# A change to a kernel

A Trainium2 kernel in raw Bass. Each change is traced through the code before it is run; then its result is given, and at the end why.

## The inputs

The reference program's inputs, by name, type and shape:

~~~text
x: float32 [3125, 64]
src: int32 [53125]
dst: int32 [53125]
edge_attr_16: float32 [53125, 16]
L0_gnn_W1: float32 [64, 64]
L0_gnn_b1: float32 [64]
L0_gnn_W2: float32 [64, 64]
L0_gnn_b2: float32 [64]
L0_gnn_gamma: float32 [64]
L0_gnn_beta: float32 [64]
L1_gnn_W1: float32 [64, 256]
L1_gnn_b1: float32 [256]
L1_gnn_W2: float32 [256, 256]
L1_gnn_b2: float32 [256]
L1_gnn_W3: float32 [256, 64]
L1_gnn_b3: float32 [64]
L2_gnn_enc_W: float32 [64, 64]
L2_gnn_enc_b: float32 [64]
L2_gnn_msg_W1: float32 [3, 144, 64]
L2_gnn_msg_b1: float32 [3, 64]
L2_gnn_msg_W2: float32 [3, 64, 64]
L2_gnn_msg_b2: float32 [3, 64]
L2_gnn_gru_Wih: float32 [3, 64, 192]
L2_gnn_gru_Whh: float32 [3, 64, 192]
L2_gnn_gru_bih: float32 [3, 192]
L2_gnn_gru_bhh: float32 [3, 192]
L2_gnn_ro_W1: float32 [64, 64]
L2_gnn_ro_b1: float32 [64]
L2_gnn_ro_W2: float32 [64, 64]
L2_gnn_ro_b2: float32 [64]
L3_gnn_W1: float32 [64, 64]
L3_gnn_a_src1: float32 [64]
L3_gnn_a_dst1: float32 [64]
L3_gnn_b1: float32 [64]
L3_gnn_W2: float32 [64, 64]
L3_gnn_a_src2: float32 [64]
L3_gnn_a_dst2: float32 [64]
L3_gnn_b2: float32 [64]
~~~

## The kernel

This version passes the check below. Parts that the changes do not touch are left out, as marked.

~~~python
from contextlib import ExitStack
import concourse.bass as bass
from concourse import mybir
F32 = mybir.dt.float32
I32 = mybir.dt.int32
I16 = mybir.dt.int16
BF16 = mybir.dt.bfloat16
ALU = mybir.AluOpType
ACT = mybir.ActivationFunctionType
AX = mybir.AxisListType
P = 128
N, E, D = 3125, 53125, 64
NT = -(-N // P)
NP = NT * P
COLS, GROUPS = 8, 4
SPAN = COLS * GROUPS
L = -(-E // P)
L = -(-L // SPAN) * SPAN
EP = P * L
NG = L // COLS
TRIPS = L // SPAN
RING, QRING, ERING = 8, 4, 4
W = D + 1
WG = D + 2
# ... lines 25 to 31 left out
NLAYER = 3
# ... lines 33 to 52 left out
def is_filled(name):
    return not any(u in name for u in UNFILLED)
def wave(phase):
    names = [name for name, _ in PHASES[phase]]
    return [(names[k], step - k) for step in range(NC + len(names) - 1) for k in reversed(range(len(names)))
            if 0 <= step - k < NC]
# ... lines 59 to 67 left out
class Pass:
    def __init__(self, k, hot, width=D, fed=(0, 0, 0, 0), lent=(0, 0, 0, 0)):
        self.k, self.hot, self.width, self.u, self.fed, self.lent = k, hot, width, sum(hot), fed, lent
        self.banks = -(-self.u // 2)
    def mine(self, q):
        return TILES[q][self.fed[q]:len(TILES[q]) - self.lent[q]]
    def theirs(self, q):
        return TILES[q][len(TILES[q]) - self.lent[q]:]
    def cold(self, j):
        return COLS - self.hot[j]
    def places(self):
        out, n = [], 0
        for h in sorted(set(self.hot), reverse=True):
            js = [j for j in range(GROUPS) if self.hot[j] == h]
            out.append((h, js, n))
            n += h * len(js)
        return out
# ... lines 85 to 95 stand in the diff
GATHERED = []
_seen = [0] * RING
for _k in range(len(PASSES)):
    for _g in range(NG):
        _s = (_k * NG + _g) % RING
# ... lines 101 to 107 stand in the diff
COUNTED = [range(n * 5, n * 5 + 5) for n in range(5)]
FIRST_AT = 9
def slot_of(k, g):
    return (k * NG + g) % RING
def stores_before(k, g):
    return (k * NG + g) // RING
def tiles(c):
    return range(c * CH // P, min(NT, (c + 1) * CH // P))
def cols(c):
    return slice(c * CH, min(NP, (c + 1) * CH))
# ... lines 118 to 128 left out
def build(nc, a, out):
    with ExitStack() as ctx:
        ctx.enter_context(nc.allow_non_contiguous_dma(reason="a few columns of one value per partition"))
        def sb(name, shape, dt=F32):
            return ctx.enter_context(nc.sbuf_tensor(name, shape, dt))
        def sem(name):
            return ctx.enter_context(nc.semaphore(name))
        def dram(name, shape, dt=F32):
            return nc.dram_tensor(name, shape, dt, kind="Internal").ap()
        tab = [dram(f"tab{k}", (NP, WG if k >= 5 else D)) for k in range(7)]
        qtab = [dram(f"qtab{l}", (NP, D)) for l in range(NLAYER)]
        adtab = [dram(f"adtab{l}", (NP, 2)) for l in range(2)]
        q_at_start = dram("q_at_start", (EP, D))
        ad_at_start = dram("ad_at_start", (EP, 2))
# ... lines 143 to 149 stand in the diff
        PLACE = {0: 0, 2: 1, 3: 2, 4: 3, 5: 4, 7: 5, 6: 6, 1: 7}
        FM = [big[:, PLACE[k] * NP:(PLACE[k] + 1) * NP] for k in range(8)]
        spans = sb("spans", [P, NP])
        src_i = sb("src_i", [P, L], I32)
        dst_f = sb("dst_f", [P, L + 1])
        same = sb("same", [P, L])
        pen = sb("pen", [P, L])
# ... lines 157 to 167 stand in the diff
        zero_row = sb("zero_row", [P, WG])
        opener = sb("opener", [P, 256 + 3 * WG], BF16)
        q_row = sb("q_row", [P, NLAYER, D])
# ... lines 171 to 173 left out
        node_i = sb("node_i", [P, NT], I32)
# ... lines 175 to 186 left out
        start_i = sb("start_i", [P, NT], I32)
        end_i = sb("end_i", [P, NT], I32)
        dst_first = sb("dst_first", [P, 1], I32)
        tail = sb("tail", [P, 2])
        tail_i = sb("tail_i", [P, 2], I32)
        row_i = sb("row_i", [P, 1], I32)
        beside_i = sb("beside_i", [P, 2], I32)
# ... lines 194 to 200 left out
        pair = sb("pair", [P, 2, 2, COLS])
        expo = sb("expo", [P, 2, 2, COLS])
        alpha = sb("alpha", [P, COLS])
        tails = sb("tails", [P, W + 2])
# ... lines 205 to 220 left out
        w_pq = sb("w_pq", [P, NLAYER, 2 * D])
        w_e = sb("w_e", [P, NLAYER * D])
        w_e_parts = sb("w_e_parts", [P, 3, NLAYER * D], BF16)
        w_e_mix = sb("w_e_mix", [P, NLAYER * D], BF16)
        node_minus = sb("node_minus", [P, NT])
        b_pq = sb("b_pq", [P, NLAYER, 2 * D])
        w_m2 = sb("w_m2", [W, NLAYER, D])
        w_rz = sb("w_rz", [P, NLAYER, P])
        w_n = sb("w_n", [P, NLAYER, P])
        b_z, b_r = sb("b_z", [P, NLAYER, 2]), sb("b_r", [P, NLAYER, 2])
        b_n = sb("b_n", [P, NLAYER, 2])
# ... lines 232 to 235 left out
            return FM[7].bitcast(BF16)[:, 0:NT * 3 * way.width].rearrange("p (t j) -> p t j", t=NT)
        beyond = big[:, 6 * NP:8 * NP]
        def hot_of(way):
# ... lines 239 to 265 stand in the diff
        hot_src_in, hot_src_made, hot_src_out = sem("hot_src_in"), sem("hot_src_made"), sem("hot_src_out")
        consts_made = sem("consts_made")
        zero_made, zeros_out = sem("zero_made"), sem("zeros_out")
        rows_ready, rows_in, rows_used = sem("rows_ready"), sem("rows_in"), sem("rows_used")
# ... lines 270 to 275 left out
        split_ready = sem("split_ready")
        src_hot_in = [sem(f"src_hot_in{s}") for s in range(2)]
        hot_ready, hot_used = sem("hot_ready"), sem("hot_used")
        hot_kept, hot_fed = ([sem(f"{name}{q}") for q in range(len(TILES))] for name in ("hot_kept", "hot_fed"))
        gap_made, lent_ready = sem("gap_made"), sem("lent_ready")
        ef_raw_in, ef_split, ef_mix_out = [sem(f"ef_raw_in{n}") for n in range(2)], sem("ef_split"), sem("ef_mix_out")
        w_e_split, w_e_in = sem("w_e_split"), sem("w_e_in")
        bank_done, evicted, parts_used = sem("bank_done"), sem("evicted"), sem("parts_used")
        gathered = [sem(f"gathered{s}") for s in range(RING)]
        slot_open = [sem(f"slot_open{s}") for s in range(RING)]
        q_in = [sem(f"q_in{s}") for s in range(QRING)]
        ef_in = [sem(f"ef_in{s}") for s in range(ERING)]
        edge_product, edge_added = sem("edge_product"), sem("edge_added")
# ... lines 289 to 364 left out
        def _(sp):
# ... lines 366 to 368 left out
            sp.dma_start(dst_i, dst_d[:, 0:L - 14]).then_inc(edges_in, 16)
            sp.dma_start(dst_tail, dst_d[:, L - 14:L]).then_inc(edges_in, 16)
            sp.dma_start(beside_i[1:P, 0:1], dst_d[0:P - 1, L - 1:L]).then_inc(edges_in, 16)
# ... lines 372 to 375 left out
            def load_sources(k, i):
                m, way = k * TRIPS + i, PASSES[k]
                if m >= 2:
                    sp.wait_ge(hot_ready, len(TILES) * (m - 1))
                    if lent_by(m - 2):
                        sp.wait_ge(lent_ready, lent_by(m - 2))
# ... lines 382 to 384 left out
            def load_edges(l, g):
                if g >= ERING:
                    sp.wait_ge(edge_product, l * NG + g - ERING + 1)
                sp.dma_start(ringE[:, g % ERING, :], ef_mix[:, g * COLS * P:(g + 1) * COLS * P]
                             ).then_inc(ef_in[g % ERING], 16)
            def load_starts(l, g):
                if g >= QRING:
                    sp.wait_ge(edge_summed, l * NG + g - QRING + 2)
                sp.dma_start(ringQ[:, g % QRING, :], q_g[:, g * COLS * D:(g + 1) * COLS * D]
                             ).then_inc(q_in[g % QRING], 16)
            def store_sums(k, g):
                w = PASSES[k].width
                sp.wait_ge(summed, k * NG + g + 1)
                sp.dma_start((sums_g if w == D else sums_wg)[:, g * COLS * w:(g + 1) * COLS * w], rows_of(k, g)
                             ).then_inc(slot_open[slot_of(k, g)], 16)
            def trip(k, i, l=None):
                if i == 0:
                    load_sources(k, 2)
                if i + 3 < TRIPS:
                    load_sources(k, i + 3)
                for j in range(GROUPS):
                    g = i * GROUPS + j
                    if l is not None:
                        if g + ERING < NG:
                            load_edges(l, g + ERING)
                        if g + QRING - 1 < NG and g:
                            load_starts(l, g + QRING - 1)
                    if k >= FIRST_FED and i + 2 < TRIPS:
                        feed_piece(k, i + 2, j)
                    store_sums(k, g)
                    if k == 0 and i + 2 < TRIPS:
# ... lines 416 to 422 stand in the diff
                    sp.wait_ge(bank_done, BANKS_BEFORE[k])
                elif q < len(TILES) - 1:
# ... lines 425 to 431 stand in the diff
            def next_sources(k):
                load_sources(k, 0)
                load_sources(k, 1)
            def load_features(n):
                if n >= 2:
                    sp.wait_ge(ef_split, n - 1)
                sp.dma_start(ef_raw[n % 2], ef_raw_d[:, n * EIGHTH:(n + 1) * EIGHTH]).then_inc(ef_raw_in[n % 2], 16)
            def store_features(n):
                sp.wait_ge(ef_split, n + 1)
                for k, (x, _) in enumerate(COMBOS):
                    sp.dma_start(ef_mix_d(k)[:, n * EIGHTH:(n + 1) * EIGHTH], ef_parts[:, x]).then_inc(ef_mix_out, 16)
# ... lines 443 to 446 left out
            for i in range(2):
                for q in range(len(TILES)):
# ... lines 449 to 452 left out
            sp.dma_start(first_d[0:NP].rearrange("(t p) o -> p (t o)", p=P), first[:]).then_inc(first_out, 16)
            sp.dma_start(first_d[NP:NP + 1], tail[P - 1:P, 1:2]).then_inc(first_out, 16)
            sp.wait_ge(first_out, 32)
            sp.dma_start(nxt[:], first_d[1:NP + 1].rearrange("(t p) o -> p (t o)", p=P)).then_inc(first_in, 16)
            row = first_d.rearrange("n o -> (n o)")
            sp.dma_start(FM[1], row[0:NP].partition_broadcast(P)).then_inc(first_in, 16)
            sp.dma_start(FM[6], row[1:NP + 1].partition_broadcast(P)).then_inc(first_in, 16)
            for i in range(FIRST_AT + 1, TRIPS):
# ... lines 461 to 463 left out
                sp.dma_start(w_e_mix[k * EF:(k + 1) * EF], w_e_parts[k * EF:(k + 1) * EF, y]).then_inc(w_e_in, 16)
            next_sources(1)
# ... lines 466 to 472 stand in the diff
                trip(1, i)
                if i < 8:
# ... lines 475 to 478 left out
            for l in range(NLAYER):
                next_sources(2 + l)
                for g in range(ERING):
                    load_edges(l, g)
                for c in range(NC):
                    sp.wait_ge(*done(f"pq{l}", c))
                    sp.dma_start(chunk_of(tab[2 + l], c), chunk(pq, c)).then_inc(table_out, 16)
# ... lines 486 to 491 stand in the diff
                for i in range(TRIPS):
                    trip(2 + l, i, l)
            for l in range(2):
                next_sources(5 + l)
                for c in range(NC):
                    sp.wait_ge(*done(f"gh{l}", c))
                    sp.dma_start(chunk_of(tab[5 + l], c), chunk(gN, c, WG)).then_inc(table_out, 16)
                    sp.dma_start(chunk_of(adtab[l], c), chunk(adN, c, 2)).then_inc(adtab_out, 16)
                feed_unit(5 + l, 0)
                sp.wait_ge(ad_scattered, 16 * NT * (l + 1))
                sp.dma_start(ad_e[:].rearrange("p l o -> p (l o)"), ad_g).then_inc(ad_in, 16)
                feed_unit(5 + l, 1)
                for i in range(TRIPS):
                    trip(5 + l, i)
            full = N // P
            for c in range(NC):
                sp.wait_ge(*done("l3_norm", c))
                t = range(tiles(c).start, min(tiles(c).stop, full))
                if len(t):
                    sp.dma_start(out[t.start * P:t.stop * P].rearrange("(t p) d -> p t d", p=P),
                                 yN[:, t.start:t.stop, 0:D]).then_inc(out_done, 16)
            sp.dma_start(out[full * P:N], yN[0:N - full * P, full, 0:D]).then_inc(out_done, 16)
            sp.wait_ge(out_done, 16 * (-(-full * P // CH) + 1))
        @block.gpsimd
        def _(pool):
# ... lines 517 to 525 left out
            def gather_group(k, g):
                way, s, j = PASSES[k], slot_of(k, g), g % GROUPS
                table = x_d if k == 0 else tab[k][:, :]
                if stores_before(k, g):
                    pool.wait_ge(slot_open[s], 16 * stores_before(k, g))
                    pool.wait_ge(summed, k * NG + g - RING + 2)
# ... lines 532 to 540 left out
            def gather_sums(k):
                for s in range(RING):
                    pool.wait_ge(slot_open[s], 16 * ((k + 1) * NG // RING + (s < (k + 1) * NG % RING)))
                source, width = (sums, D) if k < 5 else (sums_w, WG)
                for c in range(NC):
                    for t in tiles(c):
                        gather(gN[:, t, 0:width], source[:, :], end_i[:, t:t + 1]).then_inc(sums_in[c], 16)
# ... lines 548 to 557 left out
            pool.wait_ge(zeros_out, 16 * (NG + 3))
# ... lines 559 to 583 left out
        def _(act):
            def evict(k, i):
                way, m = PASSES[k], k * TRIPS + i
# ... lines 587 to 592 left out
                for b in range(way.banks):
                    n = min(2, way.u - 2 * b)
                    act.wait_ge(bank_done, BANKS_BEFORE[k] + i * way.banks + b + 1)
                    nc.scalar.copy(parts_of(way)[:, 2 * b:2 * b + n].rearrange("p u k d -> p u (k d)"),
                                   ps[:, b, :].rearrange("p (u x) -> p u x", u=2)[:, 0:n, 0:3 * way.width]
                                   ).then_inc(evicted, 1)
            gaps_made = [0]
            def make_lent(k, i, q):
                way, m = PASSES[k], k * TRIPS + i
# ... lines 602 to 608 stand in the diff
                    act.wait_ge(hot_used, (len(TILES) - 1) * (m - 1) + q + 1)
                else:
                    act.wait_ge(bank_done, BANKS_BEFORE[k] + i * way.banks)
# ... lines 612 to 618 left out
                ins.then_inc(lent_ready, 1)
            def zero_starts(g):
                act.dma_start(q_g[:, g * ZERO_W:(g + 1) * ZERO_W], zeros[:, 0:ZERO_W]).then_inc(zeros_out, 16)
            def clip(l, g):
                act.wait_ge(edge_summed, l * NG + g + 1)
                nc.scalar.activation(rows_of(2 + l, g), rows_of(2 + l, g), ACT.Relu).then_inc(clipped, 1)
            def weigh(l, g):
                act.wait_ge(gap_ready, l * NG + g + 1)
                nc.scalar.activation(expo[:, g % 2], pair[:, g % 2], ACT.Exp).then_inc(weighted, 1)
                act.wait_ge(weighted, (l * NG + g) * (COLS + 2) + 1)
                rows = rows_of(5 + l, g).rearrange("p (u d) -> p u d", d=WG)
                at = g * COLS + 1
                nc.scalar.copy(rows[:, :, 0], running_max[:, at:at + COLS]).then_inc(weighted, 1)
                for u in range(COLS):
                    nc.scalar.activation(rows[:, u, 1:WG], rows[:, u, 1:WG], ACT.Copy, scale=expo[:, g % 2, 1, u:u + 1]
                                         ).then_inc(weighted, 1)
            def act_pass(k):
                lent = any(PASSES[k].lent)
                if lent:
                    for i in range(2):
                        for q in range(len(TILES)):
                            make_lent(k, i, q)
                evict(k, 0)
                for i in range(TRIPS):
                    for j in range(GROUPS):
# ... lines 644 to 662 left out
            def bank(c, lo=0, hi=D):
                n = cols(c)
                return ps[lo:hi, c, 0:n.stop - n.start]
            def turn_to(array, rows=D):
                return lambda c, n: drain(array[0:rows, n], bank(c, 0, rows), ACT.Copy)
# ... lines 668 to 673 left out
            act.sem_inc(evicted, OPEN)
# ... lines 675 to 682 left out
            act.dma_start(ad_g, zeros).then_inc(zeros_out, 16)
            act.dma_start(sums[EP:EP + 1, :], zeros[0:1, 0:D]).then_inc(zeros_out, 16)
            act.dma_start(sums_w[EP:EP + 1, :], zeros[0:1, 0:WG]).then_inc(zeros_out, 16)
            act_pass(0)
            act.wait_ge(weights_in, 16 * len(weight_loads))
            for q in range(len(TILES)):
                act.wait_ge(hot_kept[q], 16 * TRIPS)
            run_wave("gin0", {
                "l0_T": turn_to(FM[0]),
                "l0_w1": lambda c, n: drain(FM[1][0:D, n], bank(c), ACT.Relu, c0[:, 0:1]),
                "l0_w2": lambda c, n: drain(FM[2][0:D, n], bank(c), ACT.Identity, c0[:, 1:2])})
# ... lines 694 to 701 left out
            run_wave("gin1", {
                "l1_T": turn_to(FM[0]),
                "l1_w1a": lambda c, n: drain(FM[1][:, n], bank(c, 0, P), ACT.Relu, c1[:, 0:1]),
                "l1_w1b": lambda c, n: drain(FM[2][:, n], bank(c, 0, P), ACT.Relu, c1[:, 1:2]),
                "l1_w2a": lambda c, n: drain(FM[3][:, n], bank(c, 0, P), ACT.Relu, c1[:, 2:3]),
                "l1_w2b": lambda c, n: drain(FM[4][:, n], bank(c, 0, P), ACT.Relu, c1[:, 3:4]),
                "l1_w3": lambda c, n: drain(FM[5][0:D, n], bank(c), ACT.Identity, c13[:]),
                "l1_std": std("l1_back"),
                "l2_T": turn_to(FM[0]),
                "enc": lambda c, n: drain(STATE[:, n], bank(c, D, P), ACT.Identity, enc_b[D:P])})
            for l in range(NLAYER):
                act_pass(2 + l)
                def gates(c, n, l=l):
                    drain(FM[4][D:P, n], bank(c), ACT.Sigmoid, b_z[0:D, l, 0:1])
                    return drain(FM[3][D:P, n], bank(c, D, P), ACT.Sigmoid, b_r[D:P, l, 0:1])
# ... lines 717 to 719 left out
                run_wave(f"gru{l}", {
                    f"T{l}": turn_to(FM[0], W), f"agg{l}": lambda c, n: drain(FM[1][0:D, n], bank(c), ACT.Copy),
                    f"rz{l}": gates, f"tanh{l}": new_value,
                    "ro1": lambda c, n: drain(FM[2][0:D, n], bank(c), ACT.Relu, c_ro[:, 0:1]),
                    "ro2": lambda c, n: drain(FM[3][0:D, n], bank(c), ACT.Identity, c_ro[:, 1:2]),
# ... lines 725 to 735 left out
        def _(v):
# ... lines 737 to 749 left out
            def split_table(k, table):
                way = PASSES[k]
                w, split, rest = way.width, split_of(way), rest_of(way)
                link(v.tensor_copy(split[:, :, 0:w], table))
                link(v.tensor_tensor(rest, table, split[:, :, 0:w], ALU.subtract))
                link(v.tensor_copy(split[:, :, w:2 * w], rest))
                link(v.tensor_tensor(split[:, :, 2 * w:], rest, split[:, :, w:2 * w], ALU.subtract))
                v.tensor_copy(opener[:, 0:3 * w], split[:, 0]).then_inc(split_ready, 1)
                v.wait_ge(split_ready, k + 1)
            def start_piece(k, i, q):
# ... lines 760 to 762 left out
                if k == 0 and i:
                    v.wait_ge(hot_kept[q], 16 * i)
# ... lines 765 to 767 left out
                elif q < len(TILES) - 1:
                    v.wait_ge(hot_used, (len(TILES) - 1) * (m - 1) + q + 1)
# ... lines 770 to 784 left out
            def take_products(k, i):
# ... lines 786 to 792 left out
                for h, js, n in way.places():
                    step = js[1] - js[0] if len(js) > 1 else 1
# ... lines 795 to 797 left out
                v.sem_inc(parts_used, 1)
# ... lines 799 to 803 left out
            def before_of(k, g):
                w = PASSES[k].width
                return zero_row[:, 0:w] if g == 0 else rows_of(k, g - 1)[:, (COLS - 1) * w:]
            def pooled_trip(k, i):
                take_products(k, i)
                ahead = i + 2 if i + 2 < TRIPS else None
                for j in range(GROUPS):
                    g = i * GROUPS + j
                    s = slot_of(k, g)
                    rows = rows_of(k, g)
                    v.wait_ge(gathered[s], 16 * GATHERED[k * NG + g])
                    for u in range(COLS):
                        if u == 0:
                            if g:
                                v.wait_ge(summed, k * NG + g)
                        else:
                            v.wait_ge(vchain, row_done)
                        ins = running(k, g, u, rows, before_of(k, g))
                        if u < COLS - 1:
# ... lines 823 to 830 left out
            def message_trip(l, i):
                k = 2 + l
                take_products(k, i)
                ahead = i + 2 if i + 2 < TRIPS else None
                for j in range(GROUPS):
                    g = i * GROUPS + j
                    s = slot_of(k, g)
                    rows, q = rows_of(k, g), ringQ[:, g % QRING, :]
# ... lines 839 to 850 stand in the diff
                        if x < COLS and after is not None:
                            if x:
                                v.wait_ge(vchain, q_done)
                            q_done = chain.mark(running(k, g + 1, x, after, q[:, (COLS - 1) * D:]))
# ... lines 855 to 859 left out
                        if u == 0:
                            v.wait_ge(clipped, l * NG + g + 1)
                        else:
                            v.wait_ge(vchain, row_done)
                        ins = running(k, g, u, rows, before_of(k, g))
                        if u < COLS - 1:
# ... lines 866 to 870 left out
                    v.wait_ge(summed, k * NG + g + 1)
                    if after is not None:
                        v.wait_ge(vchain, q_done)
            def attend_trip(l, i):
                k = 5 + l
                take_products(k, i)
                ahead = i + 2 if i + 2 < TRIPS else None
                for j in range(GROUPS):
                    g = i * GROUPS + j
                    s, c = slot_of(k, g), slice(g * COLS, (g + 1) * COLS)
                    top_now = running_max[:, g * COLS + 1:(g + 1) * COLS + 1]
                    rows = rows_of(k, g).rearrange("p (u d) -> p u d", d=WG)
                    both = pair[:, g % 2]
                    v.wait_ge(gathered[s], 16 * GATHERED[k * NG + g])
                    link(v.tensor_tensor(alpha[:], rows[:, :, 0], ad_e[:, c, 0], ALU.add))
# ... lines 886 to 896 left out
                    for u in range(COLS):
                        v.wait_ge(weighted, (l * NG + g) * (COLS + 2) + u + 3)
                        if u:
                            v.wait_ge(vchain, row_done)
                        elif g:
                            v.wait_ge(summed, k * NG + g)
# ... lines 903 to 921 left out
            def norm(prefix, dst):
                def go(c):
# ... lines 924 to 927 left out
                    return v.tensor_tensor(chunk(dst, c), chunk(yN, c), wide(r), ALU.mult)
                return go
            def back(name):
                def go(c):
                    v.wait_ge(*FILL(name, c))
                    link(v.tensor_tensor(chunk(yN, c), chunk(xN, c), banked(c), ALU.add))
                    return variance(c)
                return go
            def node_sums(name, k, extra):
                def go(c):
                    v.wait_ge(sums_in[c], 16 * len(tiles(c)) * (k + 1))
                    v.wait_ge(*FILL(name, c))
                    link(v.tensor_tensor(chunk(yN, c), chunk(gN, c), banked(c), ALU.add))
                    return extra(c)
                return go
            def add_x(c):
                return v.tensor_tensor(chunk(yN, c), chunk(yN, c), chunk(xN, c), ALU.add)
            def message_table(l):
                def go(c):
                    v.wait_ge(*FILL(f"pq{l}", c))
                    return v.tensor_tensor(chunk(pq, c, P), banked(c, P), b_pq[:, l, :].unsqueeze(1).to_broadcast(
# ... lines 949 to 955 stand in the diff
            link(v.memset(enc_w[:, 0:D], 0.0))
            link(v.memset(w_n[0:D, :, D:P], 0.0))
# ... lines 958 to 964 left out
            split_table(0, xN[:])
            make_unit(0, 0)
            v.wait_ge(edges_in, 6 * 16)
            link(v.tensor_copy(dst_f[:, 0:L - 14], dst_i))
            link(v.tensor_copy(dst_f[:, L - 14:L], dst_tail))
            link(v.tensor_copy(dst_f[:, L:L + 1], row_i[:]))
            link(v.tensor_copy(dst_first[:], dst_i[:, 0:1]))
            link(v.tensor_copy(tail[:], tail_i[:]))
            link(v.tensor_copy(beside[:], beside_i[:]))
            link(v.tensor_tensor(same[:, 0:1], dst_f[:, 0:1], beside[:, 0:1], ALU.is_equal))
            link(v.tensor_tensor(same[:, 1:L], dst_f[:, 1:L], dst_f[:, 0:L - 1], ALU.is_equal))
# ... lines 976 to 978 left out
            link(v.tensor_copy(FM[6], FM[1].bitcast(I32)))
            pooled_trip(0, 1)
            link(v.tensor_copy(below[:, 0:1], dst_f[:, 0:1]))
# ... lines 982 to 984 left out
            link(v.tensor_scalar(spans[:], FM[6], below[:, 0:1], None, ALU.is_gt))
            pooled_trip(0, 2)
            link(v.tensor_scalar(FM[1], FM[6], below[:, 1:2], None, ALU.is_gt))
            v.tensor_tensor(spans[:], spans[:], FM[1], ALU.subtract).then_inc(rows_ready, 1)
            pooled_trip(0, 3)
            link(v.tensor_tensor(flag[:, 0:1], beside[:, 0:1], dst_f[:, 0:1], ALU.is_equal))
            link(v.tensor_tensor(flag[:, 1:2], beside[:, 1:2], dst_f[:, L - 1:L], ALU.is_equal))
            link(v.tensor_tensor(flag[:, 2:3], dst_f[:, 0:1], dst_f[:, L - 1:L], ALU.is_equal))
            link(v.tensor_tensor(flag[:, 3:4], flag[:, 0:1], flag[:, 1:2], ALU.mult))
            link(v.tensor_tensor(flag[:, 3:4], flag[:, 3:4], flag[:, 2:3], ALU.mult))
            v.tensor_scalar(flag[:, 4:5], flag[:, 3:4], BIG, -BIG, ALU.mult, ALU.add).then_inc(pens_ready, 1)
            pooled_trip(0, 4)
            for n, batch in enumerate(COUNTED):
                for t in batch:
                    v.wait_ge(rows_in, t + 1)
                    bank = 5 + t % 3
                    link(v.tensor_scalar(running_max[:, 1:L + 1], ps[:, bank, 0:L], node_f[:, t:t + 1], 0.0, ALU.is_lt,
                                         ALU.add, accum_out=count[:, t:t + 1]))
                    v.tensor_copy(edge_row[:, t:t + 1], ps[:, bank, L:L + 1]).then_inc(rows_used, 1)
                if n == len(COUNTED) - 1:
                    v.wait_ge(rows_used, NT)
                    v.scalar_tensor_tensor(first[:], edge_row[:], float(L), count[:], ALU.mult, ALU.add
# ... lines 1007 to 1009 left out
            link(v.tensor_copy(pen_row[:, 0:P], ps[0:1, 7, 0:P]))
            v.tensor_scalar(last_row[:], pen_row[:, 1:P + 1], -1.0, None, ALU.is_lt).then_inc(lasts_ready, 1)
            v.wait_ge(lasts_turned, 1)
            link(v.tensor_copy(last_of[:], ps[:, 7, 0:1]))
# ... lines 1014 to 1034 left out
            v.scalar_tensor_tensor(spans[:], FM[6], tail[:, 1:2], FM[1], ALU.is_gt, ALU.mult).then_inc(prep_done, 1)
# ... lines 1036 to 1067 left out
            for i in range(TRIPS):
                pooled_trip(1, i)
                if i < 8:
# ... lines 1071 to 1077 left out
                    v.tensor_tensor(ef_parts[:, 2], raw, ef_parts[:, 1], ALU.subtract).then_inc(ef_split, 1)
# ... lines 1079 to 1096 left out
            for l in range(NLAYER):
                split_table(2 + l, pq[:, :, 0:D])
                make_unit(2 + l, 0)
                v.wait_ge(q_row_in, 16 * (l + 1))
                v.wait_ge(q_in[0], 16 * (l * (NG // QRING) + 1))
                for u in range(COLS):
                    link(running(2 + l, 0, u, ringQ[:, 0, :], q_row[:, l, :]))
                make_unit(2 + l, 1)
                for i in range(TRIPS):
                    message_trip(l, i)
                def count_edges(c):
                    t = tiles(c)
                    return v.tensor_copy(yN[:, t.start:t.stop, D], deg[:, t.start:t.stop])
                def cell(c, l=l):
# ... lines 1111 to 1114 left out
                    link(v.scalar_tensor_tensor(x, ps[D:P, c, 0:w], b_n[D:P, l, 1:2], FM[3][D:P, n], ALU.add,
                                                ALU.mult))
                    return v.tensor_tensor(x, x, ps[0:D, c, 0:w], ALU.add)
# ... lines 1118 to 1124 left out
                run_wave(f"gru{l}", {f"carry{l}": node_sums(f"carry{l}", 2 + l, count_edges), f"cell{l}": cell,
                                     f"state{l}": state, f"pq{l + 1}": message_table(l + 1),
                                     "l2_back": back("l2_back"), "l2_norm": norm("l2", xN),
# ... lines 1128 to 1134 stand in the diff
                link(v.tensor_tensor_scan(ad_e[:, :, 0], same[:], ad_e[:, :, 0], ad_row[:, l, 0:1], ALU.mult, ALU.add))
                make_unit(k, 1)
                for i in range(TRIPS):
                    attend_trip(l, i)
                v.sem_inc(maxima_ready, 1)
# ... lines 1140 to 1142 left out
                link(v.tensor_copy(val_row[:], ps[0:1, 7, 0:P]))
# ... lines 1144 to 1147 left out
                link(v.tensor_copy(tail_max[:, 0:1], ps[:, 7, 0:1]))
                v.tensor_tensor(tail_max[:, 1:2], running_max[:, L:L + 1], tail_max[:, 0:1], ALU.subtract
                                ).then_inc(tail_gap, 1)
                v.wait_ge(tail_scale, l + 1)
                link(v.tensor_scalar(tails[:, 0:W], last_row_of(k)[:, 1:WG], tail_max[:, 1:2], None, ALU.mult))
                link(v.tensor_tensor(tails[:, W:W + 1], tail_max[:, 0:1], last_of[:], ALU.mult))
                v.tensor_copy(tails[:, W + 1:W + 2], last_of[:]).then_inc(tails_ready, 1)
                def node_maxima(c, l=l, k=k):
# ... lines 1156 to 1158 left out
                    spanned = banked(c, W + 2)
                    link(v.tensor_tensor(tmp[:, t], no_edge[:, t], gN[:, t, 0], ALU.add))
                    link(v.tensor_scalar(tmp2[:, t], spanned[:, :, W + 1], BIG, -BIG, ALU.mult, ALU.add))
                    link(v.tensor_tensor(tmp2[:, t], tmp2[:, t], spanned[:, :, W], ALU.add))
# ... lines 1163 to 1167 left out
                def attend(c, l=l):
                    v.wait_ge(*done(f"gexp{l}", c))
                    t = slice(tiles(c).start, tiles(c).stop)
                    y, rows = chunk(yN, c), gN[:, t, 1:WG]
# ... lines 1172 to 1190 left out
        def _(pe):
# ... lines 1192 to 1200 left out
            def carries(tails, width=D):
                def go(c):
                    for j, t in enumerate(tiles(c)):
                        mm = pe.matmul(ps[:, c, j * P:j * P + width], spans[:, t * P:(t + 1) * P], tails,
# ... lines 1205 to 1207 left out
            def turn(source, width=D):
                def go(c):
                    for j, t in enumerate(tiles(c)):
                        mm = pe.transpose(ps[0:width, c, j * P:(j + 1) * P], source[:, t, 0:width], ident[:])
                    return mm
                return go
            def turn_back(source):
                def go(c):
                    for j, t in enumerate(tiles(c)):
                        mm = pe.transpose(ps[:, c, j * P:j * P + D], source[0:D, t * P:(t + 1) * P], ident[0:D, 0:D])
                    return mm
                return go
            def product(pairs, rows=D):
                def go(c):
                    n = cols(c)
                    for q, (wt, x) in enumerate(pairs):
                        mm = pe.matmul(ps[0:rows, c, 0:n.stop - n.start], wt, x[:, n], start=(q == 0),
# ... lines 1225 to 1227 left out
            def node_product(x, wt, width):
                def go(c):
                    for j, t in enumerate(tiles(c)):
                        mm = pe.matmul(ps[:, c, j * P:j * P + width], x[:, t * P:(t + 1) * P], wt, start=True,
# ... lines 1232 to 1234 left out
            def fetch_piece(k, at, q, first):
                way = PASSES[k]
                hot, split, n = hot_of(way), split_of(way), 3 * PASSES[k].width
                pe.wait_ge(hot_ready, at(len(TILES), k * TRIPS * len(TILES) + q + 1))
# ... lines 1239 to 1245 stand in the diff
                        pair, closes = 2 * b + 1 < way.u, u % 2 or u == way.u - 1
                        if t == 0 and to == 0 and not first:
                            pe.wait_ge(evicted, at(way.banks, OPEN + BANKS_BEFORE[k] - way.banks + b + 1))
                        opens = t == 0 and to == 0
                        wide = opens and pair
                        mm = pe.matmul(ps[:, b, 0:256 + n] if wide else ps[:, b, to:to + n],
                                       hot[t][:, u * P:(u + 1) * P], opener[:, 0:256 + n] if wide else split[:, t],
                                       start=opens, stop=bool(t == NT - 1 and closes))
                        if t == NT - 1 and closes:
# ... lines 1255 to 1264 stand in the diff
            def edge_products(l, s, bank, loaded, added):
                pe.wait_ge(ef_in[s], loaded)
                if added is not None:
                    pe.wait_ge(edge_added, added)
                for u in range(COLS):
                    mm = pe.matmul(ps[:, EBANK + bank, u * D:(u + 1) * D], ringE[:, s, u * P:(u + 1) * P],
                                   w_e_mix[:, l * D:(l + 1) * D], start=True, stop=True)
                mm.then_inc(edge_product, 1)
# ... lines 1273 to 1297 stand in the diff
                    if t >= 3:
# ... lines 1299 to 1321 stand in the diff
                "l1_w1a": product([(w11[:, 0:P], FM[0][0:D])], P), "l1_w1b": product([(w11[:, P:HID], FM[0][0:D])], P),
                "l1_w2a": product([(w12[:, 0, 0:P], FM[1]), (w12[:, 1, 0:P], FM[2])], P),
                "l1_w2b": product([(w12[:, 0, P:HID], FM[1]), (w12[:, 1, P:HID], FM[2])], P),
# ... lines 1325 to 1327 left out
            for l in range(NLAYER):
                pe.wait_ge(split_ready, 3 + l)
# ... lines 1330 to 1332 left out
                pe.wait_ge(summed, (3 + l) * NG)
                work = {f"carry{l}": carries(last_row_of(2 + l)), f"T{l}": turn(yN, W),
                        f"agg{l}": product([(w_m2[:, l, :], FM[0][0:W])]),
# ... lines 1336 to 1339 left out
                if l < NLAYER - 1:
                    work[f"pq{l + 1}"] = node_product(STATE, w_pq[D:P, l + 1, :], 2 * D)
                run_wave(f"gru{l}", work)
# ... lines 1343 to 1351 stand in the diff
                pe.transpose(ps[:, 7, 0:1], car_row[:, 1, :], ones[0:1, :]).then_inc(carries_turned, 1)
                pe.wait_ge(tails_ready, l + 1)
                run_wave(f"gat{l}", {f"gmax{l}": carries(tails[:], W + 2), "gT1": turn(yN),
                                     "gh1": node_product(FM[0][0:D], gw[:, 1, :], D)})
_LAID_OUT = ("x", "src", "dst", "edge_attr_16")
def kernel(**inputs):
# ... lines 1358 to 1363 left out
    arrays["x"] = np.concatenate([x, np.zeros((NP - N, D), x.dtype)])
    arrays["src"] = np.concatenate([src, np.zeros(EP - E, src.dtype)]).reshape(P, L)
    arrays["dst"] = np.concatenate([dst, np.full(EP - E, N, dst.dtype)]).reshape(P, L)
    arrays["none"] = np.full((1, 1), -1, dst.dtype)
    by_trip = arrays["src"].T.reshape(TRIPS, SPAN, P)
    for n, hot in enumerate(HOT_SETS):
        order = next(way for way in PASSES if way.hot == hot).columns()
        arrays[f"hot_src{n}"] = np.ascontiguousarray(by_trip[:, order]).reshape(P, -1)
    padded = np.concatenate([ef, np.zeros((EP - E, EF), ef.dtype)]).reshape(P, L, EF)
    arrays["edge_attr_16"] = np.ascontiguousarray(padded.transpose(2, 1, 0)).reshape(EF, L * P)
# ... lines 1374 to 1379 left out
~~~

## The check

Each version is built for the chip and then run in the instruction-level simulator with its race detector on. The run must end, and the outputs must be finite and agree with the reference within bounds. A version can fail by a data race, a semaphore race, a deadlock, NaN or inf, wrong values, a read of memory that it has not written, or a refusal by the build. The simulator fills memory that was never written with NaN and refuses most reads of bytes that still belong to an earlier tile. The race detector takes semaphore waits and drains, with what follows from them, as order. Queue order serves between TensorE's matmuls and transposes, except in the row-tile case below; on another engine it does not order a compute instruction's write after an earlier compute instruction's read, whatever the distance. It also counts as data races, when nothing orders them, two engines on one PSUM bank and 32-partition quadrant, reads included; two matmuls from different row tiles of one tiling mode into one bank and quadrant; and two Pool instructions in which different Q7 cores both read or both write the same 16 partitions, the cores being counted from each operand's start partition. A wait on an engine's compute instruction covers its earlier compute instructions. Most reads of SBUF or PSUM bytes last written under another tensor's name are refused, padding included.

## Change 1, to the kernel above

~~~diff
--- before.py
+++ after.py
@@ -85,11 +85,13 @@
     def columns(self):
         return [j * COLS + COLS - h + x for h, js, _ in self.places() for j in js for x in range(h)]
 TILES = [range(0, 7), range(7, 13), range(13, 19), range(19, NT)]
-KEPT_HOT, GIN_HOT = (3, 2, 3, 2), (3, 3, 3, 2)
-FED, LENT = (4, 3, 3, 3), (1, 1, 1, 1)
-FIRST_FED = 2
-PASSES = ([Pass(0, KEPT_HOT), Pass(1, GIN_HOT)] + [Pass(2 + l, KEPT_HOT, D, FED, LENT) for l in range(NLAYER)]
-          + [Pass(5 + l, KEPT_HOT, WG, FED) for l in range(2)])
+HOT = (3, 3, 3, 2)
+KEPT = (4, 3, 3, 3)
+FIRST_FED = 1
+PASSES = ([Pass(0, HOT, lent=(1, 1, 1, 1)), Pass(1, HOT, fed=KEPT)]
+          + [Pass(2 + l, HOT, fed=(3, 3, 2, 2), lent=(2, 1, 2, 1)) for l in range(NLAYER)]
+          + [Pass(5 + l, HOT, WG, fed=KEPT) for l in range(2)])
+LENT_BEFORE = [sum(any(way.lent) for way in PASSES[:k]) for k in range(len(PASSES))]
 HOT_SETS = sorted({way.hot for way in PASSES}, reverse=True)
 UMAX = max(way.u for way in PASSES)
 BANKS_BEFORE = [sum(w.banks for w in PASSES[:k]) * TRIPS for k in range(len(PASSES) + 1)]
@@ -101,7 +103,7 @@
         _seen[_s] += PASSES[_k].cold(_g % GROUPS)
         GATHERED.append(_seen[_s])
 AHEAD = 3
-EDGE_OPEN, EBANK = 1, 5
+EBANK = 6
 COMBOS = [(0, 0), (0, 1), (0, 2), (1, 0), (1, 1), (1, 2), (2, 0), (2, 1)]
 EIGHTH = L * EF // 8
 FAR = 3
@@ -143,7 +145,7 @@
         sums = dram("sums", (EP + 1, D))
         sums_w = dram("sums_w", (EP + 1, WG))
         first_d = dram("first_d", (NP + 1, 1))
-        kept = [dram(f"kept{q}", (TRIPS * P, FED[q] * sum(KEPT_HOT) * P), BF16) for q in range(len(TILES))]
+        kept = [dram(f"kept{q}", (TRIPS * P, KEPT[q] * sum(HOT) * P), BF16) for q in range(len(TILES))]
         ef_mix = dram("ef_mix", (len(COMBOS) * EF, L * P), BF16)
         hot_src = [dram(f"hot_src{n}", (TRIPS, sum(hot) * P), I16) for n, hot in enumerate(HOT_SETS)]
         big = sb("big", [P, 8 * NP])
@@ -157,11 +159,14 @@
         running_max = sb("running_max", [P, L + 1])
         ad_e = sb("ad_e", [P, L, 2])
         xN = sb("xN", [P, NT, D])
-        yN = sb("yN", [P, NT, W])
-        gN = sb("gN", [P, NT, WG])
+        nodes = sb("nodes", [P, NT * (W + WG)])
+        yN = nodes[:, 0:NT * W].rearrange("p (t d) -> p t d", t=NT)
+        gN = nodes[:, NT * W:].rearrange("p (t d) -> p t d", t=NT)
         ringG = sb("ringG", [P, RING, COLS * WG])
-        ringQ = sb("ringQ", [P, QRING, COLS * D])
-        ringE = sb("ringE", [P, ERING, COLS * P], BF16)
+        edge_side = sb("edge_side", [P, UMAX * 3 * D + FAR * UMAX * P // 2])
+        ringQ = edge_side[:, 0:QRING * COLS * D].rearrange("p (s n) -> p s n", s=QRING)
+        ringE = edge_side[:, QRING * COLS * D:][:, 0:ERING * COLS * P // 2].bitcast(BF16).rearrange(
+            "p (s n) -> p s n", s=ERING)
         src_hot_b = sb("src_hot_b", [P, UMAX * P], I16)
         hot_stage = [sb(f"hot_stage{n}", [P, TRIPS * sum(hot)], I32) for n, hot in enumerate(HOT_SETS)]
         hot_stage_h = [sb(f"hot_stage_h{n}", [P, TRIPS * sum(hot)], I16) for n, hot in enumerate(HOT_SETS)]
@@ -239,27 +244,28 @@
             size = way.u * P
             fit = min(NT, 5 * NP * 2 // size)
             near = big[:, 0:5 * NP].bitcast(BF16)[:, 0:fit * size].rearrange("p (t e) -> p t e", t=fit)
-            far = beyond.bitcast(BF16)[:, 0:FAR * size].rearrange("p (t e) -> p t e", t=FAR)
+            home = (edge_side[:, UMAX * 3 * D:] if way.k == 0 else nodes[:] if 2 <= way.k < 5 else beyond)
+            far = home[:, 0:FAR * size // 2].bitcast(BF16).rearrange("p (t e) -> p t e", t=FAR)
             return [near[:, t] if t < fit else far[:, t - fit] for t in range(NT)]
-        def fed_tiles(q):
-            size = sum(KEPT_HOT) * P
-            return big[:, 0:5 * NP].bitcast(BF16)[:, TILES[q].start * size:(TILES[q].start + FED[q]) * size]
+        def first_tiles(q, n):
+            size = sum(HOT) * P
+            return big[:, 0:5 * NP].bitcast(BF16)[:, TILES[q].start * size:(TILES[q].start + n) * size]
         def parts_of(way):
             if way.k == 0:
-                home = ringQ[:].rearrange("p s n -> p (s n)")
+                home = edge_side[:]
             elif 2 <= way.k < 5:
                 home = FM[6]
             else:
                 home = beyond[:, FAR * UMAX * P // 2:]
             return home[:, 0:way.u * 3 * way.width].rearrange("p (u k d) -> p u k d", k=3, d=way.width)
         def rest_of(way):
-            home = yN[:].rearrange("p t d -> p (t d)") if 2 <= way.k < 5 else ringQ[:].rearrange("p s n -> p (s n)")
+            home = edge_side[:]
             return home[:, 0:NT * way.width].rearrange("p (t d) -> p t d", d=way.width)
-        ef_raw = [ringQ[:].rearrange("p s n -> p (s n)")[:, n * EIGHTH:(n + 1) * EIGHTH] for n in range(2)]
-        ef_parts = ringE[:].rearrange("p s n -> p (s n)")[:, 0:3 * EIGHTH].rearrange("p (k n) -> p k n", k=3)
+        ef_raw = [edge_side[:, n * EIGHTH:(n + 1) * EIGHTH] for n in range(2)]
+        ef_parts = ringE.rearrange("p s n -> p (s n)")[:, 0:3 * EIGHTH].rearrange("p (k n) -> p k n", k=3)
         src_hot = [FM[7][:, 2496:2496 + UMAX * P // 2].bitcast(I16), src_hot_b[:]]
-        zeros = gN[:].rearrange("p t d -> p (t d)")[:, 0:2 * L]
-        dst_i = gN[:].rearrange("p t d -> p (t d)")[:, 2 * L:3 * L - 14].bitcast(I32)
+        zeros = gN.rearrange("p t d -> p (t d)")[:, 0:2 * L]
+        dst_i = gN.rearrange("p t d -> p (t d)")[:, 2 * L:3 * L - 14].bitcast(I32)
         dst_tail = ad_e[:].rearrange("p l o -> p (l o)")[:, 0:14].bitcast(I32)
         ps = ctx.enter_context(nc.psum_tensor("ps", [P, 8, 512], F32))
         src_in, edges_in, x_in, weights_in = sem("src_in"), sem("edges_in"), sem("x_in"), sem("weights_in")
@@ -416,7 +422,7 @@
                         keep_piece(i + 2, j)
             def keep_piece(i, q):
                 sp.wait_ge(hot_ready, len(TILES) * i + q + 1)
-                sp.dma_start(kept[q][i * P:(i + 1) * P], fed_tiles(q)).then_inc(hot_kept[q], 16)
+                sp.dma_start(kept[q][i * P:(i + 1) * P], first_tiles(q, KEPT[q])).then_inc(hot_kept[q], 16)
             def feed_piece(k, i, q):
                 way, m = PASSES[k], k * TRIPS + i
                 if i == 0:
@@ -425,7 +431,8 @@
                     sp.wait_ge(hot_used, (len(TILES) - 1) * (m - 1) + q + 1)
                 else:
                     sp.wait_ge(bank_done, BANKS_BEFORE[k] + i * way.banks)
-                sp.dma_start(fed_tiles(q), kept[q][i * P:(i + 1) * P]).then_inc(hot_fed[q], 16)
+                n = way.fed[q]
+                sp.dma_start(first_tiles(q, n), kept[q][i * P:(i + 1) * P, 0:n * way.u * P]).then_inc(hot_fed[q], 16)
             def feed_unit(k, i):
                 for q in range(len(TILES)):
                     feed_piece(k, i, q)
@@ -466,7 +473,9 @@
             for c in range(NC):
                 sp.wait_ge(*done("l0_norm", c))
                 sp.dma_start(chunk_of(tab[1], c), chunk(xN, c)).then_inc(table_out, 16)
+            feed_unit(1, 0)
             sp.wait_ge(split_ready, 2)
+            feed_unit(1, 1)
             load_features(0)
             load_features(1)
             for i in range(TRIPS):
@@ -486,6 +495,7 @@
                     sp.dma_start(chunk_of(qtab[l], c), chunk(pq, c, 2 * D)[:, :, D:]).then_inc(qtable_out, 16)
                 feed_unit(2 + l, 0)
                 sp.wait_ge(q_scattered, 16 * NT * (l + 1))
+                sp.wait_ge(split_ready, 3 + l)
                 for g in range(QRING):
                     load_starts(l, g)
                 feed_unit(2 + l, 1)
@@ -602,7 +612,9 @@
                 if q == 0:
                     act.wait_ge(src_hot_in[m % 2], 16 * (m // 2 + 1))
                 if i == 0:
-                    if q == 0:
+                    if q == 0 and k == 0:
+                        act.wait_ge(split_ready, 1)
+                    elif q == 0:
                         act.wait_ge(bank_done, BANKS_BEFORE[k])
                         act.wait_ge(*done(f"pq{k - 2}", NC - 1))
                 elif q < len(TILES) - 1:
@@ -839,12 +851,12 @@
                     after = ringQ[:, (g + 1) % QRING, :] if g + 1 < NG else None
                     v.wait_ge(gathered[s], 16 * GATHERED[k * NG + g])
                     v.wait_ge(edge_product, l * NG + g + 1)
-                    v.tensor_tensor(rows, rows, ps[:, EBANK + g % 3, :], ALU.add).then_inc(edge_added, 1)
+                    v.tensor_tensor(rows, rows, ps[:, EBANK + g % 2, :], ALU.add).then_inc(edge_added, 1)
                     if after is not None:
                         v.wait_ge(q_in[(g + 1) % QRING], 16 * (l * (NG // QRING) + (g + 1) // QRING + 1))
                     if ahead is not None:
                         start_piece(k, ahead, j)
-                    v.wait_ge(edge_added, EDGE_OPEN + l * NG + g + 1)
+                    v.wait_ge(edge_added, l * NG + g + 1)
                     v.tensor_tensor(rows, rows, q, ALU.add).then_inc(edge_summed, 1)
                     row_done = q_done = None
                     for x in range(COLS + AHEAD):
@@ -949,7 +961,6 @@
                         [P, len(tiles(c)), P]), ALU.add)
                 return go
             v.memset(zeros, 0.0).then_inc(zero_made, 1)
-            v.sem_inc(edge_added, EDGE_OPEN)
             link(v.memset(zero_row[:], 0.0))
             link(v.memset(opener[:], 0.0))
             link(v.memset(b_pq[:, :, 0:D], 0.0))
@@ -1128,7 +1139,7 @@
                                      "gh0": attention_table(0)})
             for l in range(2):
                 k = 5 + l
-                split_table(k, gN[:])
+                split_table(k, gN)
                 make_unit(k, 0)
                 v.wait_ge(ad_in, 16 * (l + 1))
                 v.wait_ge(ad_row_in, 16 * (l + 1))
@@ -1239,7 +1250,7 @@
                 if way.fed[q]:
                     pe.wait_ge(hot_fed[q], at(16, (k - FIRST_FED) * TRIPS * 16 + 16))
                 if way.lent[q]:
-                    pe.wait_ge(lent_ready, at(len(TILES), (k - 2) * TRIPS * len(TILES) + q + 1))
+                    pe.wait_ge(lent_ready, at(len(TILES), LENT_BEFORE[k] * TRIPS * len(TILES) + q + 1))
                 for t in TILES[q]:
                     for u in range(way.u):
                         b, to = u // 2, u % 2 * 256
@@ -1255,10 +1266,8 @@
                             mm.then_inc(bank_done, 1)
                 if q < len(TILES) - 1:
                     mm.then_inc(hot_used, 1)
-            def fixed(i):
+            def trip_of(i):
                 return lambda times, plus: i * times + plus
-            def looped(i, step=1, plus_i=0):
-                return lambda times, plus: i * (times * step) + (times * plus_i + plus)
             def fetch_unit(k, at, first=False):
                 for q in range(len(TILES)):
                     fetch_piece(k, at, q, first)
@@ -1273,25 +1282,21 @@
             def message_pass(l):
                 k, loads = 2 + l, l * (NG // ERING)
                 def single(g):
-                    edge_products(l, g % ERING, g % 3, 16 * (loads + g // ERING + 1),
-                                  EDGE_OPEN + l * NG + g - 2 if l * NG + g > 2 else None)
+                    edge_products(l, g % ERING, g % 2, 16 * (loads + g // ERING + 1), l * NG + g - 1 if g >= 2 else None)
                 for g in range(2):
                     single(g)
-                fetch_unit(k, fixed(0), True)
-                with pe.Fori(0, (TRIPS - 1) // 3) as r:
-                    for x in range(3):
-                        at = looped(r, 3, x + 1)
-                        for q in range(len(TILES)):
-                            fetch_piece(k, at, q, False)
-                            g = 4 * x + q + 2
-                            edge_products(l, g % ERING, g % 3, r * 48 + 16 * (loads + g // ERING + 1),
-                                          r * 12 + (EDGE_OPEN + l * NG + g - 2))
+                fetch_unit(k, trip_of(0), True)
+                with pe.Fori(1, TRIPS) as i:
+                    for q in range(len(TILES)):
+                        fetch_piece(k, trip_of(i), q, False)
+                        edge_products(l, (q + 2) % ERING, q % 2, i * 16 + 16 * (loads + (q + 2) // ERING),
+                                      i * GROUPS + (l * NG + q + 1 - GROUPS))
                 for g in range(NG - 2, NG):
                     single(g)
             pe.wait_ge(split_ready, 1)
-            fetch_unit(0, fixed(0), True)
+            fetch_unit(0, trip_of(0), True)
             with pe.Fori(1, 6) as i:
-                fetch_unit(0, looped(i))
+                fetch_unit(0, trip_of(i))
             pe.wait_ge(rows_ready, 1)
             for n, batch in enumerate(COUNTED):
                 for t in batch:
@@ -1299,23 +1304,23 @@
                         pe.wait_ge(rows_used, t - 2)
                     pe.matmul(ps[:, 5 + t % 3, 0:L + 1], spans[:, t * P:(t + 1) * P], dst_f[:], start=True, stop=True
                               ).then_inc(rows_in, 1)
-                fetch_unit(0, fixed(6 + n))
+                fetch_unit(0, trip_of(6 + n))
             pe.wait_ge(rows_used, NT)
             pe.wait_ge(pens_ready, 1)
             pe.transpose(ps[0:1, 7, 0:P], flag[:, 4:5], ident[:]).then_inc(pens_turned, 1)
             pe.wait_ge(lasts_ready, 1)
             pe.transpose(ps[:, 7, 0:1], last_row[:], ones[0:1, :]).then_inc(lasts_turned, 1)
             with pe.Fori(11, TRIPS) as i:
-                fetch_unit(0, looped(i))
+                fetch_unit(0, trip_of(i))
             pe.wait_ge(weights_in, 16 * len(weight_loads))
             pe.wait_ge(summed, NG)
             run_wave("gin0", {"l0_carry": carries(last_row_of(0)), "l0_T": turn(yN),
                               "l0_w1": product([(w01[:], FM[0][0:D])]), "l0_w2": product([(w02[:], FM[1][0:D])])})
             run_wave("gin0_end", {"l0_back": turn_back(FM[1])})
             pe.wait_ge(split_ready, 2)
-            fetch_unit(1, fixed(0), True)
+            fetch_unit(1, trip_of(0), True)
             with pe.Fori(1, TRIPS) as i:
-                fetch_unit(1, looped(i))
+                fetch_unit(1, trip_of(i))
             pe.wait_ge(summed, 2 * NG)
             run_wave("gin1", {
                 "l1_carry": carries(last_row_of(1)), "l1_T": turn(yN),
@@ -1343,9 +1348,9 @@
             for l in range(2):
                 k = 5 + l
                 pe.wait_ge(split_ready, k + 1)
-                fetch_unit(k, fixed(0), True)
+                fetch_unit(k, trip_of(0), True)
                 with pe.Fori(1, TRIPS) as i:
-                    fetch_unit(k, looped(i))
+                    fetch_unit(k, trip_of(i))
                 pe.wait_ge(maxima_ready, l + 1)
                 pe.transpose(ps[0:1, 7, 0:P], running_max[:, L:L + 1], ident[:]).then_inc(maxima_turned, 1)
                 pe.wait_ge(carries_ready, l + 1)
~~~

### Trace

1. Hunks in diff order.
   - Constants: `HOT = (3, 3, 3, 2)` for every pass, `KEPT`, `FIRST_FED = 1`, lent tiles in pass 0, new fed/lent splits, `LENT_BEFORE`.
   - `EBANK` goes from 5 to 6, and `EDGE_OPEN` goes away.
   - `kept` DRAM width.
   - `nodes` joins `yN` and `gN`; `edge_side` joins `ringQ` and `ringE`.
   - `hot_of`, `first_tiles`, `parts_of`, `rest_of`, `ef_raw`, `ef_parts`, `zeros` and `dst_i` get new homes.
   - `keep_piece` and `feed_piece` widths.
   - `feed_unit(1, 0)` and `feed_unit(1, 1)` are added.
   - `split_ready` wait before `load_starts`.
   - `make_lent` has a pass 0 branch.
   - Edge products use two PSUM banks; `sem_inc(edge_added, EDGE_OPEN)` is removed.
   - `split_table(k, gN)`.
   - `lent_ready` base; `fixed`/`looped` become `trip_of`; the message loop runs once per trip.

2. Shapes. NT = 25, NP = 3200, L = 416, NG = 52, TRIPS = 13. `HOT` sums to u = 11, so `self.banks = -(-11 // 2)` = 6. The old passes 0 and 2 to 6 had u = 10 and 5 banks; only pass 1 had 6. Every pass now writes PSUM banks 0 to 5 through `ps[:, b, ...]` with `b = u // 2`, the last being b = 5 for u = 10.

3. Space. `nodes` has 25 * 131 words, the same as `yN` and `gN` together. `edge_side` has 11 * 192 + 3 * 11 * 64 = 4224 words, 16896 B, against 8192 + 8192 = 16384 B. `HOT_SETS` drops from two entries to one, so a `hot_stage` of 130 I32 and a `hot_stage_h` of 130 I16 go, which is 780 B less. The net is smaller, and no refusal for space follows.

4. Homes. `size` = 1408, so `fit` = min(25, 32000 // 1408) = 22, and tiles 22 to 24 are far. Far needs 2112 words. In pass 0 it takes `edge_side[2112:4224]`, and parts take 11 * 192 = 2112 words below it; they are disjoint. In passes 2 to 4 far takes 2112 of the 3275 words of `nodes`. In pass 5 parts take 2112 + 2178 = 4290 of the 6400 words of `beyond`. `ringQ` is words 0 to 2047 and `ringE` 2048 to 4095, both inside. `rest_of` needs at most 1650 words. The sizes close.

5. Does `rest_of` in passes 2 to 4, now in `edge_side`, meet the ring loads? The rest uses words 0 to 1599, which are `ringQ`. The added `sp.wait_ge(split_ready, 3 + l)` stands before `load_starts`. `ringE` begins at 2048, so early `load_edges` is disjoint. This closes.

6. Edge banks. `EBANK + g % 2` gives banks 6 and 7, outside 0 to 5. Group g may overwrite its bank once group g - 2 has been added, which is `edge_added` at least l*52 + g - 1. Straight code: `l * NG + g - 1 if g >= 2`, agreeing. Loop: i = 1, q = 0 is g = 2 and gives 4 + 52l + 1 - 4 = 52l + 1, agreeing. i = 6, q = 3 is g = 25 and gives 24 + 52l + 0 = 52l + 24, agreeing. i = 12, q = 3 is g = 49 and gives 52l + 48, agreeing. With no opening increment, the reader's `wait_ge(edge_added, l * NG + g + 1)` also matches. The load count for g = 2 is 16 * 1 + 16 * loads, and for g = 4 (i = 1, q = 2) 16 + 16 * (loads + 1); both fit g // 4 + 1 loads. This closes.

7. `lent_ready`. `LENT_BEFORE` is 0 for pass 0, 1 for passes 1 and 2, 2 for pass 3 and 3 for pass 4. Each lending pass makes 13 * 4 increments, so the PE targets agree with that. The body of `lent_by` is left out.

8. Which other users of PSUM run amid pass 0, now that it holds six banks? TensorE issues `fetch_unit(0, trip_of(i))` for i = 1 to 5. It then waits `rows_ready` 1 and runs `pe.matmul(ps[:, 5 + t % 3, 0:L + 1], spans..., start=True, stop=True)` for t = 0 to 4, then `fetch_unit(0, trip_of(6))`, and so on. The banks for t = 0, 1, 2, 3, 4 are 5, 6, 7, 5, 6. VectorE reads with `bank = 5 + t % 3`. Neither line is changed by the diff. With five banks (0 to 4) they were disjoint from the products; with six, bank 5 is shared.

9. Does anything hold the t = 0 write until trip 5's bank 5 has been evicted? ScalarE reads it in `evict` after `wait_ge(bank_done, BANKS_BEFORE[k] + i * way.banks + b + 1)` = 0 + 30 + 5 + 1 = 36. TensorE raises `bank_done` to 36 at the end of trip 5 and goes on to t = 0 with only `rows_ready` ahead of it. `rows_ready` is raised by VectorE between `pooled_trip(0, 2)` and `pooled_trip(0, 3)`, which says nothing of trip 5's eviction. For t < 3 the `rows_used` wait is not taken. The ScalarE copy of `ps[:, 5, :]` columns 0 to 191 (u = 10, n = 1) and the TensorE write of columns 0 to 416 are therefore unordered, with all four quadrants shared.

10. Does the reverse direction have an order? After t = 3 (bank 5) and t = 4, `fetch_unit(0, trip_of(6))` opens bank 5. Its wait is `evicted` at `OPEN + BANKS_BEFORE[k] - way.banks + b + 1` plus six per trip, a ScalarE count for trip 5. VectorE's `tensor_scalar(..., ps[:, bank, 0:L], ...)` and `tensor_copy` for t = 3 raise `rows_used` to 4, but TensorE had waited only t - 2 = 2 at t = 4. So the product write into bank 5 is not ordered after VectorE's read. The Trainium skill's PSUM page states that the chip does not arbitrate between two engines on one bank and quadrant; it raises a collision. The same repeats in later batches.

11. Could the queue or a chained wait close step 9? TensorE order covers only its own writes, and the ScalarE read is on another engine. An `evicted` wait inside trip 5 for bank 5 names trip 4's eviction. Nothing printed names trip 5's before t = 0.

12. Weighing. Space, the edge bank rotation and the shared buffers close as far as printed. The bank 5 overlap in pass 0 is met on every schedule, first between the trip 5 eviction and the t = 0 count matmul, then between the VectorE count read and the trip 6 products. Overwritten products would also give wrong values, but the race detector meets the unordered pair first. The forecast is a data race on PSUM bank 5.

Verdict before the run: it fails with a data race (chance of passing: 3 in 100).

### Result

The version failed with a data race.

~~~text
PsumBankConflict: PSUM bank conflict (core 0): Activation READ(ps) and the earlier PE WRITE(ps) both use PSUM bank 5, partitions 0-31, and nothing orders them: the earlier instruction is PE instruction #1651 and engine Activation is only synchronized with PE instructions through #1650.
Prior Instruction I-31620 :  PE Matmult wait:S[rows_ready]>=1 out=[dt.float32@ps_set+2560:[[4096, 128], [1, 417]]] in=[dt.float32@dst_f_set:[[417, 128], [1, 417]], dt.float32@spans_set:[[3200, 128], [1, 128]]] start_tensor_calc=True stop_tensor_calc=True tile_size=(128, 128) tile_position=(0, 0)  update:S[rows_in]++1
Current Instruction I-10354 : ACT TensorCopy wait:S[bank_done]>=36 out=[dt.float32@edge_side_set+1920:[[4224, 128], [1, 192]]] in=[dt.float32@ps_set+2560:[[4096, 128], [1, 192]]]  update:S[evicted]++1
~~~

## Trying a fix

Steps 8 to 10 found it: PE #1651 is the `t = 0` count matmul, and ScalarE's `bank_done` 36 read is trip 5's bank 5 eviction. Counting must stay in banks 6 and 7, reusing a bank only after the count two earlier was read.

~~~diff
--- before.py
+++ after.py
@@ -1009,5 +1009,5 @@
                 for t in batch:
                     v.wait_ge(rows_in, t + 1)
-                    bank = 5 + t % 3
+                    bank = 6 + t % 2
                     link(v.tensor_scalar(running_max[:, 1:L + 1], ps[:, bank, 0:L], node_f[:, t:t + 1], 0.0, ALU.is_lt,
                                          ALU.add, accum_out=count[:, t:t + 1]))
@@ -1301,7 +1301,7 @@
             for n, batch in enumerate(COUNTED):
                 for t in batch:
-                    if t >= 3:
-                        pe.wait_ge(rows_used, t - 2)
-                    pe.matmul(ps[:, 5 + t % 3, 0:L + 1], spans[:, t * P:(t + 1) * P], dst_f[:], start=True, stop=True
+                    if t >= 2:
+                        pe.wait_ge(rows_used, t - 1)
+                    pe.matmul(ps[:, 6 + t % 2, 0:L + 1], spans[:, t * P:(t + 1) * P], dst_f[:], start=True, stop=True
                               ).then_inc(rows_in, 1)
                 fetch_unit(0, trip_of(6 + n))
~~~

Products keep banks 0 to 5 and counts take 6 and 7. The matmul for `t` waits `rows_used` at `t - 1`, so both VectorE reads for `t - 2` are over. VectorE reaches the first batch after `pooled_trip(0, 4)`, for which TensorE has already issued trip 5, so the earlier wait should not deadlock. The bank 7 transposes still follow `rows_used` at `NT`. The main risk is a later fault in the shared buffers or in left-out lines. Chance of passing: 77 in 100.

The patched version passed the check.

The pass confirms that the counts can live in banks 6 and 7 beside six product banks, though the patched version was not run on a chip. The patch cures the fault: eviction and count no longer share a bank, and `rows_used` at `t - 1` is the order that two banks need. It gives up the third count bank, so TensorE may run one count matmul less ahead of VectorE. The bank numbers and the new wait were not tested apart.

## Why change 1 failed

The deciding rule comes from the check and the Trainium skill's PSUM page: two engines on one bank and quadrant need an order. The page reports a collision error and wrong data on trn2, and a late copy would also take count values for products. A chip would therefore be harmed whenever the two meet; this was not run. Before the change, pass 0's five product banks, 0 to 4, protected the counting lines.

The trace in hindsight. The verdict before the run was right. Steps 8 and 9 decided it, and both hold. Step 10's second pair, VectorE's `t = 3` read against trip 6's products, is not named by the message and was not run alone; the patched version lacks it, since the counts leave bank 5. Step 7 left `lent_by` unread. The patched version keeps the new homes, the edge bank rotation and the `lent_ready` targets, and it passed, so the check found no fault in what steps 3 to 7 examined.

To carry over. When a change raises the number of PSUM banks a pass uses, list every other PSUM access interleaved with that pass, unchanged lines included, and check that each shares no bank and quadrant with the pass or is ordered against the pass's writes and evictions there.
